# A change to a kernel

A Trainium2 kernel in Tile for eight cores. Each change is traced through the code before it is run; then its result is given, and at the end why.

## The inputs

From the reference program:

~~~python
kernel_name = 'mk_pixart_seq_d1_seqx_r4_5fe24f'
~~~

The reference program's inputs, by name, type and shape, before any split over the cores:

~~~text
x: bfloat16 [16, 256, 256]
cond_1024: bfloat16 [16, 256]
ctx_1024: bfloat16 [16, 256, 256]
L0_xcond_W_mod: bfloat16 [256, 1536]
L0_xcond_b_mod: bfloat16 [1536]
L0_xcond_W_qkv: bfloat16 [256, 768]
L0_xcond_b_qkv: bfloat16 [768]
L0_xcond_W_proj: bfloat16 [256, 256]
L0_xcond_b_proj: bfloat16 [256]
L0_xcond_W_qc: bfloat16 [256, 256]
L0_xcond_b_qc: bfloat16 [256]
L0_xcond_W_kvc: bfloat16 [256, 512]
L0_xcond_b_kvc: bfloat16 [512]
L0_xcond_W_cproj: bfloat16 [256, 256]
L0_xcond_b_cproj: bfloat16 [256]
L0_xcond_W_mlp1: bfloat16 [256, 1024]
L0_xcond_b_mlp1: bfloat16 [1024]
L0_xcond_W_mlp2: bfloat16 [1024, 256]
L0_xcond_b_mlp2: bfloat16 [256]
~~~

## The kernel

This version passes the check below.

~~~python
from concourse import mybir
from concourse.libnrt import PhysicalAddress
from concourse.masks import make_identity
from concourse.replica_groups import get_dma_mask_from_physical, logical_to_physical_core_id
ACT = mybir.ActivationFunctionType
ALU = mybir.AluOpType
BF = mybir.dt.bfloat16
F32 = mybir.dt.float32
EPS = 1e-6
W8 = ("core_a", "core_b", "hbm")
def input_shard_spec():
    return {
        "x": (W8, None, None),
        "cond_1024": (W8, None),
        "ctx_1024": (W8, None, None),
    }
def kernel(tc, ins, outs):
    nc = tc.nc
    out = outs[0]
    g = lambda n: ins["L0_xcond_" + n]
    with (
        tc.sbuf_pool(name="w", bufs=1) as wp,
        tc.psum_pool(name="ps", bufs=2) as pS,
        tc.psum_pool(name="pm", bufs=4) as pM,
    ):
        sb = lambda shape, dt, name: wp.tile(shape, dt, name=name)
        misc = lambda name, dt=F32: pM.tile([128, 512], dt, name=name, tag="M")
        xt = [sb([128, 2, 256], BF, f"x{b}") for b in range(2)]
        ct = [sb([128, 2, 256], BF, f"c{b}") for b in range(2)]
        rows = sb([32, 128], BF, "rows")
        brow = sb([1, 5, 256], BF, "brow")
        bgate = sb([1, 2, 256], BF, "bgate")
        wmod = sb([128, 2, 1536], BF, "wmod")
        wqkv = sb([128, 2, 768], BF, "wqkv")
        wproj = sb([128, 2, 256], BF, "wproj")
        wqc = sb([128, 2, 256], BF, "wqc")
        wkvc = sb([128, 2, 512], BF, "wkvc")
        wcproj = sb([128, 2, 256], BF, "wcproj")
        wm1 = sb([128, 2, 1024], BF, "wm1")
        wm2 = sb([128, 8, 256], BF, "wm2")
        kc = lambda w: w.rearrange("(k p) n -> p k n", p=128)
        tok = lambda t, b: t[b].rearrange("(p j) d -> p j d", j=2)
        vec = lambda v, lo, n: v[lo * 128:(lo + n) * 128].rearrange("(c p) -> c p", p=128)
        row = lambda v, lo: v[lo:lo + 256].unsqueeze(0)
        nc.scalar.preload_act_table_set("natural_log_exp_and_others")
        nc.sync.dma_start(out=xt[0][:], in_=tok(ins["x"], 0))
        nc.scalar.dma_start(out=rows[28:32, :], in_=ins["cond_1024"].rearrange("b (k p) -> (b k) p", p=128))
        nc.sync.dma_start(out=wmod[:, :, 0:512], in_=kc(g("W_mod"))[:, :, 0:512])
        nc.scalar.dma_start(out=rows[0:12, :], in_=vec(g("b_mod"), 0, 12))
        nc.gpsimd.dma_start(out=rows[12:16, :], in_=vec(g("b_qkv"), 0, 4))
        nc.gpsimd.dma_start(out=rows[16:18, :], in_=vec(g("b_qc"), 0, 2))
        nc.gpsimd.dma_start(out=rows[18:20, :], in_=vec(g("b_kvc"), 0, 2))
        nc.gpsimd.dma_start(out=rows[20:28, :], in_=vec(g("b_mlp1"), 0, 8))
        nc.sync.dma_start(out=wqkv[:], in_=kc(g("W_qkv")))
        nc.sync.dma_start(out=xt[1][:], in_=tok(ins["x"], 1))
        nc.scalar.dma_start(out=ct[0][:], in_=tok(ins["ctx_1024"], 0))
        nc.sync.dma_start(out=wkvc[:], in_=kc(g("W_kvc")))
        nc.sync.dma_start(out=wmod[:, :, 512:768], in_=kc(g("W_mod"))[:, :, 512:768])
        nc.sync.dma_start(out=wproj[:], in_=kc(g("W_proj")))
        for i, (nm, lo) in enumerate([("b_qkv", 512), ("b_proj", 0), ("b_kvc", 256), ("b_cproj", 0), ("b_mlp2", 0)]):
            nc.gpsimd.dma_start(out=brow[:, i, :], in_=row(g(nm), lo))
        nc.gpsimd.dma_start(out=bgate[:, 0, :], in_=row(g("b_mod"), 512))
        nc.gpsimd.dma_start(out=bgate[:, 1, :], in_=row(g("b_mod"), 1280))
        nc.sync.dma_start(out=wqc[:], in_=kc(g("W_qc")))
        nc.sync.dma_start(out=ct[1][:], in_=tok(ins["ctx_1024"], 1))
        nc.sync.dma_start(out=wcproj[:], in_=kc(g("W_cproj")))
        nc.sync.dma_start(out=wmod[:, :, 768:1536], in_=kc(g("W_mod"))[:, :, 768:1536])
        nc.sync.dma_start(out=wm1[:], in_=kc(g("W_mlp1")))
        nc.sync.dma_start(out=wm2[:], in_=kc(g("W_mlp2")))
        ident = sb([128, 128], BF, "ident")
        make_identity(nc, ident[:])
        ones = sb([1, 256], BF, "ones")
        nc.vector.memset(ones[:], 1.0)
        mhalf = sb([128, 2], F32, "mhalf")
        nc.vector.memset(mhalf[:], -0.5)
        epsb = sb([128, 1], F32, "epsb")
        nc.vector.memset(epsb[:], EPS)
        par = sb([128, 2], F32, "par")
        pm = misc("par_ps")
        nc.vector.memset(par[:], 0.0)
        idr = ident[:].rearrange("p (a e s) -> p a e s", e=2, s=16)
        for e in range(2):
            nc.vector.tensor_reduce(par[:, e:e + 1], idr[:, :, e, :], axis=mybir.AxisListType.XY, op=ALU.add)
        vaug = {}
        for b in range(2):
            for a in "sc":
                vaug[a, b] = sb([128, 2, 16, 17], BF, f"vaug{a}{b}")
                nc.gpsimd.memset(vaug[a, b][:, :, :, 16:17], 1.0)
        def stats(src, name, on_pool):
            st = sb([128, 2, 6], F32, name + "st")
            mv = sb([128, 2, 2], F32, name + "mv")
            rs = sb([128, 2], F32, name + "rs")
            for j in range(2):
                nc.vector.bn_stats(st[:, j, :], src[:, j, :])
                nc.vector.bn_aggr(mv[:, j, :], st[:, j, :])
            if on_pool:
                ve = sb([128, 2], F32, name + "ve")
                nc.vector.tensor_scalar(ve[:], mv[:, :, 1], EPS, None, ALU.add)
                nc.gpsimd.tensor_tensor(rs[:], ve[:], mhalf[:], ALU.pow)
            else:
                lv = sb([128, 2], F32, name + "lv")
                nc.scalar.activation(lv[:], mv[:, :, 1], ACT.Ln, bias=epsb[:])
                nc.scalar.activation(rs[:], lv[:], ACT.Exp, scale=-0.5)
            return mv, rs
        def norm_T(src, name, on_pool, scale=None, shift=None, eng=None):
            eng = eng or nc.vector
            mv, rs = stats(src, name, on_pool)
            xn = sb([128, 2, 256], BF, name + "xn")
            for j in range(2):
                nc.vector.tensor_scalar(xn[:, j, :], src[:, j, :], mv[:, j, 0:1], rs[:, j:j + 1], ALU.subtract, ALU.mult)
            xT = sb([128, 2, 256], BF, name + "xT")
            tp = misc(name + "tp", BF)
            tpv = tp[:].rearrange("p (c t) -> p c t", c=2)
            for c in range(2):
                for j in range(2):
                    nc.tensor.transpose(tpv[:, c, j * 128:(j + 1) * 128], xn[:, j, c * 128:(c + 1) * 128], ident[:])
            if scale is None:
                nc.vector.tensor_copy(xT[:], tpv)
            else:
                for c in range(2):
                    nc.vector.tensor_scalar(xT[:, c, :], tpv[:, c, :], scale(c), shift(c), ALU.mult, ALU.add)
            return xT
        def chan_proj(w, lo, xT, name):
            ps = misc(name)
            psv = ps[:].rearrange("p (m t) -> p m t", m=2)
            for m in range(2):
                for k in range(2):
                    nc.tensor.matmul(psv[:, m, :], lhsT=w[:, k, lo + m * 128: lo + (m + 1) * 128], rhs=xT[:, k, :], start=k == 0, stop=k == 1)
            return psv
        def tok_proj(w, lo, xT, bias, name, nk=2):
            ps = misc(name)
            psv = ps[:].rearrange("p (j d) -> p j d", j=2)
            for j in range(2):
                for k in range(nk):
                    nc.tensor.matmul(psv[:, j, :], lhsT=xT[:, k, j * 128:(j + 1) * 128], rhs=w[:, k, lo:lo + 256], start=k == 0, stop=False)
                nc.tensor.matmul(psv[:, j, :], lhsT=ones[:, 0:128], rhs=bias, start=False, stop=True)
            return psv
        def q_evac(psv, bcol, name):
            q = sb([128, 2, 256], BF, name)
            for m in range(2):
                nc.vector.tensor_scalar(q[:, m, :], psv[:, m, :], bcol(m), None, ALU.add)
            return q
        def k_evac(psv, bcol, name):
            k = sb([128, 2, 2, 256], BF, name)
            for m in range(2):
                for e in range(2):
                    nc.vector.tensor_scalar(k[:, m, e, :], psv[:, m, :], bcol(m), par[:, e:e + 1], ALU.add, ALU.mult)
            return k
        def v_evac(psv, va):
            nc.vector.tensor_copy(va[:, :, :, 0:16], psv.rearrange("p j (h d) -> p j h d", d=16))
        def attention(q, k, va, name):
            pv = [misc(f"{name}pv{t}") for t in range(2)]
            for c in range(2):
                for e in range(2):
                    for gp in range(2):
                        S = pS.tile([128, 2, 2, 256], F32, name=f"{name}S", tag="S")
                        for kk in range(2):
                            for u in range(2):
                                r = 32 * (2 * gp + u)
                                nc.tensor.matmul(S[:, u, kk, :], lhsT=k[r:r + 32, c, e, kk * 128:(kk + 1) * 128], rhs=q[r:r + 32, c, :], start=True, stop=True, tile_position=(r, 0))
                        P = wp.tile([128, 2, 2, 256], BF, name=f"{name}P", tag="P", bufs=8)
                        nc.scalar.activation(P[:], S[:], ACT.Exp, scale=0.25)
                        for u in range(2):
                            h = c * 8 + (2 * gp + u) * 2 + e
                            for t in range(2):
                                for kk in range(2):
                                    nc.tensor.matmul(pv[t][:, h * 17:h * 17 + 17], lhsT=P[:, u, kk, t * 128:(t + 1) * 128], rhs=va[:, kk, h, :], start=kk == 0, stop=kk == 1)
            o = sb([128, 2, 256], BF, name + "o")
            oT = sb([128, 2, 256], BF, name + "oT")
            tp = misc(name + "tp", BF)
            tpv = tp[:].rearrange("p (c t) -> p c t", c=2)
            for t in range(2):
                pvv = pv[t][:, 0:272].rearrange("p (h d) -> p h d", d=17)
                rec = sb([128, 16], F32, f"{name}rec{t}")
                nc.vector.reciprocal(rec[:], pvv[:, :, 16])
                nc.vector.tensor_tensor(o[:, t, :].rearrange("p (h d) -> p h d", d=16), pvv[:, :, 0:16], rec[:].unsqueeze(2).to_broadcast([128, 16, 16]), ALU.mult)
                for c in range(2):
                    nc.tensor.transpose(tpv[:, c, t * 128:(t + 1) * 128], o[:, t, c * 128:(c + 1) * 128], ident[:])
            nc.vector.tensor_copy(oT[:], tpv)
            return oT
        cols_ps = misc("cols_ps", BF)
        nc.tensor.transpose(cols_ps[:, 0:32], rows[:], ident[0:32, 0:32])
        cols = sb([128, 32], F32, "cols")
        nc.vector.tensor_copy(cols[:], cols_ps[:, 0:32])
        col = lambda i: cols[:, i:i + 1]
        cl = sb([128, 4], F32, "cl")
        ce = sb([128, 4], F32, "ce")
        sl = sb([128, 2, 2], BF, "sl")
        nc.vector.tensor_scalar(cl[:], cols[:, 28:32], -80.0, None, ALU.max)
        nc.scalar.activation(ce[:], cl[:], ACT.Exp, scale=-1.0)
        nc.vector.tensor_scalar(ce[:], ce[:], 1.0, None, ALU.add)
        nc.vector.reciprocal(ce[:], ce[:])
        nc.vector.tensor_tensor(sl[:].rearrange("p b k -> p (b k)"), ce[:], cols[:, 28:32], ALU.mult)
        mod = sb([128, 8, 2], F32, "mod")
        def mod_cols(i0, src0, name):
            ps = misc(name)
            for i in range(4):
                for k in range(2):
                    nc.tensor.matmul(ps[:, 2 * i:2 * i + 2], lhsT=wmod[:, k, (src0 + i) * 128:(src0 + i + 1) * 128], rhs=sl[:, :, k], start=k == 0, stop=k == 1)
            for i in range(4):
                nc.vector.tensor_scalar(mod[:, i0 + i, :], ps[:, 2 * i:2 * i + 2], col(src0 + i), 1.0 if i >= 2 else 0.0, ALU.add, ALU.add)
        sbc = sb([128, 2, 2, 128], BF, "sbc")
        def gate_bc(lo, bi, b, name):
            ps = misc(name)
            for k in range(2):
                nc.tensor.matmul(ps[:, 0:256], lhsT=sbc[:, b, k, :], rhs=wmod[:, k, lo:lo + 256], start=k == 0, stop=False)
            nc.tensor.matmul(ps[:, 0:256], lhsT=ones[:, 0:128], rhs=bgate[:, bi, :], start=False, stop=True)
            gt = sb([128, 256], BF, name + "s")
            nc.vector.tensor_copy(gt[:], ps[:, 0:256])
            return gt
        wpg, bpg, wm2g, bm2g = [], [], [], []
        def gate_a():
            for b in range(2):
                ga = gate_bc(512, 0, b, f"ga{b}")
                w = sb([128, 2, 256], BF, f"wpg{b}")
                for k in range(2):
                    nc.gpsimd.tensor_tensor(w[:, k, :], wproj[:, k, :], ga[:], ALU.mult)
                br = sb([1, 256], BF, f"bpg{b}")
                nc.gpsimd.tensor_tensor(br[:], brow[:, 1, :], ga[0:1, :], ALU.mult)
                wpg.append(w)
                bpg.append(br)
        def gate_m():
            for b in range(2):
                gm = gate_bc(1280, 1, b, f"gm{b}")
                w = sb([128, 8, 256], BF, f"wm2g{b}")
                for k in range(8):
                    nc.gpsimd.tensor_tensor(w[:, k, :], wm2[:, k, :], gm[:], ALU.mult)
                br = sb([1, 256], BF, f"bm2g{b}")
                nc.gpsimd.tensor_tensor(br[:], brow[:, 4, :], gm[0:1, :], ALU.mult)
                wm2g.append(w)
                bm2g.append(br)
        def self_prep(b):
            n = f"s{b}"
            xT = norm_T(xt[b], n, False, lambda c: mod[:, 2 + c, b:b + 1], lambda c: mod[:, c, b:b + 1])
            qp = chan_proj(wqkv, 0, xT, n + "qp")
            q = q_evac(qp, lambda m: col(12 + m), n + "q")
            kp = chan_proj(wqkv, 256, xT, n + "kp")
            k = k_evac(kp, lambda m: col(14 + m), n + "k")
            vp = tok_proj(wqkv, 512, xT, brow[:, 0, :], n + "vp")
            v_evac(vp, vaug["s", b])
            return q, k
        def ctx_prep(b):
            n = f"t{b}"
            cT = norm_T(ct[b], n, True)
            kp = chan_proj(wkvc, 0, cT, n + "kp")
            k = k_evac(kp, lambda m: col(18 + m), n + "k")
            vp = tok_proj(wkvc, 256, cT, brow[:, 2, :], n + "vp")
            v_evac(vp, vaug["c", b])
            return k
        def post_self(b, oT):
            n = f"u{b}"
            pp = tok_proj(wpg[b], 0, oT, bpg[b][:], n + "pp")
            x1 = sb([128, 2, 256], F32, n + "x1")
            nc.vector.tensor_tensor(x1[:], pp, xt[b][:], ALU.add)
            xT = norm_T(x1, n, True)
            qp = chan_proj(wqc, 0, xT, n + "qp")
            q = q_evac(qp, lambda m: col(16 + m), n + "q")
            return x1, q
        def post_cross(b, oT, x1):
            n = f"v{b}"
            pp = tok_proj(wcproj, 0, oT, brow[:, 3, :], n + "pp")
            x2 = sb([128, 2, 256], F32, n + "x2")
            nc.vector.tensor_tensor(x2[:], pp, x1[:], ALU.add)
            xT = norm_T(x2, n, True, lambda c: mod[:, 6 + c, b:b + 1], lambda c: mod[:, 4 + c, b:b + 1])
            return x2, xT
        def mlp(b, x2, xT, y):
            n = f"m{b}"
            hT = sb([128, 8, 256], BF, n + "h")
            for i in range(4):
                hp = chan_proj(wm1, 256 * i, xT, f"{n}hp{i}")
                for m in range(2):
                    nc.scalar.activation(hT[:, 2 * i + m, :], hp[:, m, :], ACT.Gelu_apprx_tanh, bias=col(20 + 2 * i + m))
            yp = tok_proj(wm2g[b], 0, hT, bm2g[b][:], n + "yp", nk=8)
            nc.vector.tensor_tensor(y, yp, x2[:], ALU.add)
        mod_cols(0, 0, "modA")
        q0, k0 = self_prep(0)
        oT0 = attention(q0, k0, vaug["s", 0], "as0")
        q1, k1 = self_prep(1)
        nc.vector.tensor_copy(sbc[:], sl[:].unsqueeze(3).to_broadcast([128, 2, 2, 128]))
        gate_a()
        oT1 = attention(q1, k1, vaug["s", 1], "as1")
        kc0 = ctx_prep(0)
        x10, qc0 = post_self(0, oT0)
        cT0 = attention(qc0, kc0, vaug["c", 0], "ac0")
        kc1 = ctx_prep(1)
        x11, qc1 = post_self(1, oT1)
        mod_cols(4, 6, "modM")
        gate_m()
        cT1 = attention(qc1, kc1, vaug["c", 1], "ac1")
        y = sb([128, 2, 2, 256], BF, "y")
        x20, mT0 = post_cross(0, cT0, x10)
        mlp(0, x20, mT0, y[:, 0])
        x21, mT1 = post_cross(1, cT1, x11)
        mlp(1, x21, mT1, y[:, 1])
        every = sb([128, 8, 1024], BF, "every")
        ov = out.rearrange("(r b) (p j) d -> p r b (j d)", r=8, p=128)
        ev = every[:].rearrange("p r (b f) -> p r b f", b=2)
        mine = y[:].rearrange("p b j d -> p (b j d)")
        with tc.collective(replica_groups=[list(range(8))], shared_outs=[every[:]], sems=7) as cc:
            for arm in tc.SwitchCoreId([mybir.EngineType.Pool, mybir.EngineType.SP]):
                r = arm.logical % 8
                phys = lambda i: PhysicalAddress.from_phys(logical_to_physical_core_id(arm.logical - r + i, arm.node_id_4))
                if r == 0:
                    cc.wait_entry_barrier(synchronizes=[])
                    nc.sync.dma_start(out=ov[:, 0], in_=y[:].rearrange("p b j d -> p b (j d)"))
                    for s in range(1, 8):
                        mask = get_dma_mask_from_physical(phys(s).phys, arm.pa.phys)
                        cc.wait_inc(cc.sems[s - 1], bin(mask).count("1"), acquire=[every[:, s]])
                        nc.sync.dma_start(out=ov[:, s], in_=ev[:, s])
                else:
                    dst = phys(0)
                    mask = get_dma_mask_from_physical(arm.pa.phys, dst.phys)
                    cc.remote_dma(every[:, r], mine, remote_sem=cc.sems[r - 1], pid=dst.pnc, routing_id=dst.rid, dma_engine_mask=mask)
~~~

## The check

Each version is built for the chip and then run in the instruction-level simulator with its race detector on. The run must end, and the outputs must be finite and agree with the reference within bounds. A version can fail by a data race, a semaphore race, a deadlock, NaN or inf, wrong values, a read of memory that it has not written, or a refusal by the build. The simulator fills memory that was never written with NaN and refuses most reads of bytes that still belong to an earlier tile. Tile gives a tile its slot at its first write; tiles of one tag take their slots in the order in which the code first writes them, while other ready work may be reordered; a deadlock over slots is found when the kernel is built. The race detector takes semaphore waits and drains, with what follows from them, as order. Queue order serves between TensorE's matmuls and transposes, except in the row-tile case below; on another engine it does not order a compute instruction's write after an earlier compute instruction's read, whatever the distance. It also counts as data races, when nothing orders them, two engines on one PSUM bank and 32-partition quadrant, reads included; two matmuls from different row tiles of one tiling mode into one bank and quadrant; and two Pool instructions in which different Q7 cores both read or both write the same 16 partitions, the cores being counted from each operand's start partition. A wait on an engine's compute instruction covers its earlier compute instructions. Most reads of SBUF or PSUM bytes last written under another tensor's name are refused, padding included.

## Change 1, to the kernel above

~~~diff
--- before.py
+++ after.py
@@ -4,9 +4,11 @@
 from concourse.replica_groups import get_dma_mask_from_physical, logical_to_physical_core_id
 ACT = mybir.ActivationFunctionType
 ALU = mybir.AluOpType
+AX = mybir.AxisListType
 BF = mybir.dt.bfloat16
 F32 = mybir.dt.float32
 EPS = 1e-6
+SAFE = 57600.0
 W8 = ("core_a", "core_b", "hbm")
 def input_shard_spec():
     return {
@@ -21,14 +23,22 @@
     with (
         tc.sbuf_pool(name="w", bufs=1) as wp,
         tc.psum_pool(name="ps", bufs=2) as pS,
-        tc.psum_pool(name="pm", bufs=4) as pM,
+        tc.psum_pool(name="pv", bufs=1) as pV,
+        tc.psum_pool(name="pm", bufs=1) as pM,
     ):
         sb = lambda shape, dt, name: wp.tile(shape, dt, name=name)
-        misc = lambda name, dt=F32: pM.tile([128, 512], dt, name=name, tag="M")
+        mbank = pM.tile([128, 2, 256], F32, name="mbank")
+        turn = [0]
+        def half(name):
+            turn[0] ^= 1
+            return mbank[:, turn[0], :]
+        halfb = lambda name: half(name).bitcast(BF)
+        big = lambda name: pS.tile([128, 3, 2, 256], F32, name=name, tag="S")
         xt = [sb([128, 2, 256], BF, f"x{b}") for b in range(2)]
         ct = [sb([128, 2, 256], BF, f"c{b}") for b in range(2)]
-        rows = sb([32, 128], BF, "rows")
-        brow = sb([1, 5, 256], BF, "brow")
+        rowsA = sb([22, 128], BF, "rowsA")
+        rowsB = sb([14, 128], BF, "rowsB")
+        brow = sb([1, 3, 256], BF, "brow")
         bgate = sb([1, 2, 256], BF, "bgate")
         wmod = sb([128, 2, 1536], BF, "wmod")
         wqkv = sb([128, 2, 768], BF, "wqkv")
@@ -40,58 +50,60 @@
         wm2 = sb([128, 8, 256], BF, "wm2")
         kc = lambda w: w.rearrange("(k p) n -> p k n", p=128)
         tok = lambda t, b: t[b].rearrange("(p j) d -> p j d", j=2)
-        vec = lambda v, lo, n: v[lo * 128:(lo + n) * 128].rearrange("(c p) -> c p", p=128)
+        vec = lambda v: v.rearrange("(c p) -> c p", p=128)
         row = lambda v, lo: v[lo:lo + 256].unsqueeze(0)
+        nc.sync.dma_start(out=xt[0][:], in_=tok(ins["x"], 0))
+        nc.scalar.dma_start(out=rowsA[0:4, :], in_=ins["cond_1024"].rearrange("b (k p) -> (b k) p", p=128))
         nc.scalar.preload_act_table_set("natural_log_exp_and_others")
-        nc.sync.dma_start(out=xt[0][:], in_=tok(ins["x"], 0))
-        nc.scalar.dma_start(out=rows[28:32, :], in_=ins["cond_1024"].rearrange("b (k p) -> (b k) p", p=128))
         nc.sync.dma_start(out=wmod[:, :, 0:512], in_=kc(g("W_mod"))[:, :, 0:512])
-        nc.scalar.dma_start(out=rows[0:12, :], in_=vec(g("b_mod"), 0, 12))
-        nc.gpsimd.dma_start(out=rows[12:16, :], in_=vec(g("b_qkv"), 0, 4))
-        nc.gpsimd.dma_start(out=rows[16:18, :], in_=vec(g("b_qc"), 0, 2))
-        nc.gpsimd.dma_start(out=rows[18:20, :], in_=vec(g("b_kvc"), 0, 2))
-        nc.gpsimd.dma_start(out=rows[20:28, :], in_=vec(g("b_mlp1"), 0, 8))
+        nc.scalar.dma_start(out=rowsA[4:16, :], in_=vec(g("b_mod")))
+        nc.scalar.dma_start(out=rowsA[16:22, :], in_=vec(g("b_qkv")))
         nc.sync.dma_start(out=wqkv[:], in_=kc(g("W_qkv")))
         nc.sync.dma_start(out=xt[1][:], in_=tok(ins["x"], 1))
-        nc.scalar.dma_start(out=ct[0][:], in_=tok(ins["ctx_1024"], 0))
-        nc.sync.dma_start(out=wkvc[:], in_=kc(g("W_kvc")))
+        nc.sync.dma_start(out=ct[0][:], in_=tok(ins["ctx_1024"], 0))
         nc.sync.dma_start(out=wmod[:, :, 512:768], in_=kc(g("W_mod"))[:, :, 512:768])
         nc.sync.dma_start(out=wproj[:], in_=kc(g("W_proj")))
-        for i, (nm, lo) in enumerate([("b_qkv", 512), ("b_proj", 0), ("b_kvc", 256), ("b_cproj", 0), ("b_mlp2", 0)]):
-            nc.gpsimd.dma_start(out=brow[:, i, :], in_=row(g(nm), lo))
-        nc.gpsimd.dma_start(out=bgate[:, 0, :], in_=row(g("b_mod"), 512))
-        nc.gpsimd.dma_start(out=bgate[:, 1, :], in_=row(g("b_mod"), 1280))
+        nc.sync.dma_start(out=wkvc[:], in_=kc(g("W_kvc")))
+        nc.sync.dma_start(out=ct[1][:], in_=tok(ins["ctx_1024"], 1))
         nc.sync.dma_start(out=wqc[:], in_=kc(g("W_qc")))
-        nc.sync.dma_start(out=ct[1][:], in_=tok(ins["ctx_1024"], 1))
         nc.sync.dma_start(out=wcproj[:], in_=kc(g("W_cproj")))
         nc.sync.dma_start(out=wmod[:, :, 768:1536], in_=kc(g("W_mod"))[:, :, 768:1536])
         nc.sync.dma_start(out=wm1[:], in_=kc(g("W_mlp1")))
         nc.sync.dma_start(out=wm2[:], in_=kc(g("W_mlp2")))
         ident = sb([128, 128], BF, "ident")
         make_identity(nc, ident[:])
+        nc.gpsimd.dma_start(out=bgate[:, 0, :], in_=row(g("b_mod"), 512))
+        nc.gpsimd.dma_start(out=brow[:, 0, :], in_=row(g("b_proj"), 0))
+        nc.gpsimd.dma_start(out=rowsB[0:2, :], in_=vec(g("b_qc")))
+        nc.gpsimd.dma_start(out=rowsB[2:6, :], in_=vec(g("b_kvc")))
+        nc.gpsimd.dma_start(out=rowsB[6:14, :], in_=vec(g("b_mlp1")))
+        nc.gpsimd.dma_start(out=brow[:, 1, :], in_=row(g("b_cproj"), 0))
+        nc.gpsimd.dma_start(out=bgate[:, 1, :], in_=row(g("b_mod"), 1280))
+        nc.gpsimd.dma_start(out=brow[:, 2, :], in_=row(g("b_mlp2"), 0))
         ones = sb([1, 256], BF, "ones")
         nc.vector.memset(ones[:], 1.0)
         mhalf = sb([128, 2], F32, "mhalf")
         nc.vector.memset(mhalf[:], -0.5)
         epsb = sb([128, 1], F32, "epsb")
         nc.vector.memset(epsb[:], EPS)
+        vaug = {}
+        for a in "sc":
+            for b in range(2):
+                vaug[a, b] = sb([128, 2, 16, 17], BF, f"vaug{a}{b}")
+                nc.vector.memset(vaug[a, b][:, :, :, 16:17], 1.0)
+        blk8 = sb([128, 8], BF, "blk8")
         par = sb([128, 2], F32, "par")
-        pm = misc("par_ps")
-        nc.vector.memset(par[:], 0.0)
-        idr = ident[:].rearrange("p (a e s) -> p a e s", e=2, s=16)
-        for e in range(2):
-            nc.vector.tensor_reduce(par[:, e:e + 1], idr[:, :, e, :], axis=mybir.AxisListType.XY, op=ALU.add)
-        vaug = {}
-        for b in range(2):
-            for a in "sc":
-                vaug[a, b] = sb([128, 2, 16, 17], BF, f"vaug{a}{b}")
-                nc.gpsimd.memset(vaug[a, b][:, :, :, 16:17], 1.0)
+        with nc.allow_low_precision("sums of 0/1 entries"):
+            nc.vector.tensor_reduce(blk8[:], ident[:].rearrange("p (h s) -> p h s", s=16), axis=AX.X, op=ALU.add)
+        nc.vector.tensor_reduce(par[:], blk8[:].rearrange("p (a e) -> p e a", e=2), axis=AX.X, op=ALU.add)
+        rmin = sb([1, 4], F32, "rmin")
         def stats(src, name, on_pool):
             st = sb([128, 2, 6], F32, name + "st")
             mv = sb([128, 2, 2], F32, name + "mv")
             rs = sb([128, 2], F32, name + "rs")
             for j in range(2):
                 nc.vector.bn_stats(st[:, j, :], src[:, j, :])
+            for j in range(2):
                 nc.vector.bn_aggr(mv[:, j, :], st[:, j, :])
             if on_pool:
                 ve = sb([128, 2], F32, name + "ve")
@@ -102,196 +114,294 @@
                 nc.scalar.activation(lv[:], mv[:, :, 1], ACT.Ln, bias=epsb[:])
                 nc.scalar.activation(rs[:], lv[:], ACT.Exp, scale=-0.5)
             return mv, rs
-        def norm_T(src, name, on_pool, scale=None, shift=None, eng=None):
-            eng = eng or nc.vector
+        def norm_T(src, name, xT, on_pool, eng, mod_b=None):
             mv, rs = stats(src, name, on_pool)
             xn = sb([128, 2, 256], BF, name + "xn")
             for j in range(2):
-                nc.vector.tensor_scalar(xn[:, j, :], src[:, j, :], mv[:, j, 0:1], rs[:, j:j + 1], ALU.subtract, ALU.mult)
-            xT = sb([128, 2, 256], BF, name + "xT")
-            tp = misc(name + "tp", BF)
-            tpv = tp[:].rearrange("p (c t) -> p c t", c=2)
+                eng.tensor_scalar(xn[:, j, :], src[:, j, :], mv[:, j, 0:1], rs[:, j:j + 1], ALU.subtract, ALU.mult)
+            yield
+            tp = halfb(name + "tp")
+            tpv = tp.rearrange("p (c t) -> p c t", c=2)
             for c in range(2):
                 for j in range(2):
                     nc.tensor.transpose(tpv[:, c, j * 128:(j + 1) * 128], xn[:, j, c * 128:(c + 1) * 128], ident[:])
-            if scale is None:
+            if mod_b is None:
                 nc.vector.tensor_copy(xT[:], tpv)
             else:
+                i0, b = mod_b
                 for c in range(2):
-                    nc.vector.tensor_scalar(xT[:, c, :], tpv[:, c, :], scale(c), shift(c), ALU.mult, ALU.add)
-            return xT
-        def chan_proj(w, lo, xT, name):
-            ps = misc(name)
-            psv = ps[:].rearrange("p (m t) -> p m t", m=2)
+                    nc.vector.tensor_scalar(xT[:, c, :], tpv[:, c, :], mod[:, i0 + 2 + c, b:b + 1], mod[:, i0 + c, b:b + 1], ALU.mult, ALU.add)
+            yield
+        def chan_mm(ps, w, lo, xT):
+            for k in range(2):
+                nc.tensor.matmul(ps, lhsT=w[:, k, lo:lo + 128], rhs=xT[:, k, :], start=k == 0, stop=k == 1)
+        def tok_mm(ps, w, lo, xT, j, bias, nk=2):
+            for k in range(nk):
+                nc.tensor.matmul(ps, lhsT=xT[:, k, j * 128:(j + 1) * 128], rhs=w[:, k, lo:lo + 256], start=k == 0, stop=bias is None and k == nk - 1)
+            if bias is not None:
+                nc.tensor.matmul(ps, lhsT=ones[:, 0:128], rhs=bias, start=False, stop=True)
+        def bias_evac(dst, ps, bcol, on_act):
+            if on_act:
+                nc.scalar.activation(dst, ps, ACT.Identity, bias=bcol)
+            else:
+                nc.vector.tensor_scalar(dst, ps, bcol, None, ALU.add)
+        def make_q(w, lo, xT, bcol, q, n, on_act=False):
             for m in range(2):
-                for k in range(2):
-                    nc.tensor.matmul(psv[:, m, :], lhsT=w[:, k, lo + m * 128: lo + (m + 1) * 128], rhs=xT[:, k, :], start=k == 0, stop=k == 1)
-            return psv
-        def tok_proj(w, lo, xT, bias, name, nk=2):
-            ps = misc(name)
-            psv = ps[:].rearrange("p (j d) -> p j d", j=2)
-            for j in range(2):
-                for k in range(nk):
-                    nc.tensor.matmul(psv[:, j, :], lhsT=xT[:, k, j * 128:(j + 1) * 128], rhs=w[:, k, lo:lo + 256], start=k == 0, stop=False)
-                nc.tensor.matmul(psv[:, j, :], lhsT=ones[:, 0:128], rhs=bias, start=False, stop=True)
-            return psv
-        def q_evac(psv, bcol, name):
-            q = sb([128, 2, 256], BF, name)
-            for m in range(2):
-                nc.vector.tensor_scalar(q[:, m, :], psv[:, m, :], bcol(m), None, ALU.add)
-            return q
-        def k_evac(psv, bcol, name):
-            k = sb([128, 2, 2, 256], BF, name)
-            for m in range(2):
-                for e in range(2):
-                    nc.vector.tensor_scalar(k[:, m, e, :], psv[:, m, :], bcol(m), par[:, e:e + 1], ALU.add, ALU.mult)
-            return k
-        def v_evac(psv, va):
-            nc.vector.tensor_copy(va[:, :, :, 0:16], psv.rearrange("p j (h d) -> p j h d", d=16))
-        def attention(q, k, va, name):
-            pv = [misc(f"{name}pv{t}") for t in range(2)]
-            for c in range(2):
-                for e in range(2):
-                    for gp in range(2):
-                        S = pS.tile([128, 2, 2, 256], F32, name=f"{name}S", tag="S")
-                        for kk in range(2):
-                            for u in range(2):
-                                r = 32 * (2 * gp + u)
-                                nc.tensor.matmul(S[:, u, kk, :], lhsT=k[r:r + 32, c, e, kk * 128:(kk + 1) * 128], rhs=q[r:r + 32, c, :], start=True, stop=True, tile_position=(r, 0))
-                        P = wp.tile([128, 2, 2, 256], BF, name=f"{name}P", tag="P", bufs=8)
-                        nc.scalar.activation(P[:], S[:], ACT.Exp, scale=0.25)
-                        for u in range(2):
-                            h = c * 8 + (2 * gp + u) * 2 + e
-                            for t in range(2):
-                                for kk in range(2):
-                                    nc.tensor.matmul(pv[t][:, h * 17:h * 17 + 17], lhsT=P[:, u, kk, t * 128:(t + 1) * 128], rhs=va[:, kk, h, :], start=kk == 0, stop=kk == 1)
-            o = sb([128, 2, 256], BF, name + "o")
-            oT = sb([128, 2, 256], BF, name + "oT")
-            tp = misc(name + "tp", BF)
-            tpv = tp[:].rearrange("p (c t) -> p c t", c=2)
-            for t in range(2):
-                pvv = pv[t][:, 0:272].rearrange("p (h d) -> p h d", d=17)
-                rec = sb([128, 16], F32, f"{name}rec{t}")
-                nc.vector.reciprocal(rec[:], pvv[:, :, 16])
-                nc.vector.tensor_tensor(o[:, t, :].rearrange("p (h d) -> p h d", d=16), pvv[:, :, 0:16], rec[:].unsqueeze(2).to_broadcast([128, 16, 16]), ALU.mult)
-                for c in range(2):
-                    nc.tensor.transpose(tpv[:, c, t * 128:(t + 1) * 128], o[:, t, c * 128:(c + 1) * 128], ident[:])
-            nc.vector.tensor_copy(oT[:], tpv)
-            return oT
-        cols_ps = misc("cols_ps", BF)
-        nc.tensor.transpose(cols_ps[:, 0:32], rows[:], ident[0:32, 0:32])
-        cols = sb([128, 32], F32, "cols")
-        nc.vector.tensor_copy(cols[:], cols_ps[:, 0:32])
-        col = lambda i: cols[:, i:i + 1]
-        cl = sb([128, 4], F32, "cl")
-        ce = sb([128, 4], F32, "ce")
+                ps = half(f"{n}qp{m}")
+                chan_mm(ps[:], w, lo + m * 128, xT)
+                bias_evac(q[:, m, :], ps[:], bcol(m), on_act)
+                yield
+        def make_v(w, lo, xT, va, n, on_act=False):
+            for j in range(2):
+                ps = half(f"{n}vp{j}")
+                tok_mm(ps[:], w, lo, xT, j, None)
+                src = ps.rearrange("p (h d) -> p h d", d=16)
+                if on_act:
+                    nc.scalar.copy(va[:, j, :, 0:16], src)
+                else:
+                    nc.vector.tensor_copy(va[:, j, :, 0:16], src)
+                yield
+        def norms(t, n, eng):
+            sq = sb([128, 2, 256], BF, n + "sq")
+            eng.tensor_tensor(sq[:], t[:], t[:], ALU.mult)
+            yield
+            ps = half(n + "np")
+            for i in range(4):
+                c, tt = i // 2, i % 2
+                nc.tensor.matmul(ps[:, i * 8:i * 8 + 8], lhsT=sq[:, c, tt * 128:(tt + 1) * 128], rhs=blk8[:], start=True, stop=True)
+            mx = sb([128, 1], BF, n + "mx")
+            nc.vector.tensor_reduce(mx[:], ps[:, 0:32], axis=AX.X, op=ALU.max)
+            yield
+            pr = half(n + "pr")
+            nc.tensor.matmul(pr[0:1, 0:128], lhsT=mx[:], rhs=ident[:], start=True, stop=True)
+            m1 = sb([1, 1], F32, n + "m1")
+            nc.vector.tensor_reduce(m1[:], pr[0:1, 0:128], axis=AX.X, op=ALU.max)
+            res[n] = m1
+            yield
+        res = {}
+        def guard_r(n, ai, qn, kn):
+            t = sb([1, 2], F32, n + "t")
+            rb = sb([1, 1], BF, n + "rb")
+            nc.vector.tensor_scalar(t[:, 0:1], res[qn][:], res[kn][:], 1e-30, ALU.mult, ALU.max)
+            nc.vector.reciprocal(t[:, 1:2], t[:, 0:1])
+            nc.vector.tensor_scalar(rmin[:, ai:ai + 1], t[:, 1:2], SAFE, 1.0, ALU.mult, ALU.min)
+            nc.vector.tensor_copy(rb[:], rmin[:, ai:ai + 1])
+            ps = half(n + "rp")
+            nc.tensor.matmul(ps[:, 0:1], lhsT=ones[:, 0:128], rhs=rb[:], start=True, stop=True)
+            pr = sb([128, 2], F32, n + "parr")
+            nc.vector.tensor_tensor(pr[:], par[:], ps[:, 0:1].to_broadcast([128, 2]), ALU.mult)
+            res[n] = pr
+            yield
+        def mask_k(k, kf, scale, eng, on_act=False):
+            for e in range(2):
+                if e == 1 and on_act:
+                    nc.scalar.activation(k[:, :, e, :], kf[:], ACT.Copy, scale=scale[:, e:e + 1])
+                else:
+                    eng.tensor_scalar(k[:, :, e, :], kf[:], scale[:, e:e + 1], None, ALU.mult)
+            yield
+        colsA = sb([128, 22], F32, "colsA")
+        colsB = sb([128, 14], F32, "colsB")
         sl = sb([128, 2, 2], BF, "sl")
-        nc.vector.tensor_scalar(cl[:], cols[:, 28:32], -80.0, None, ALU.max)
-        nc.scalar.activation(ce[:], cl[:], ACT.Exp, scale=-1.0)
-        nc.vector.tensor_scalar(ce[:], ce[:], 1.0, None, ALU.add)
-        nc.vector.reciprocal(ce[:], ce[:])
-        nc.vector.tensor_tensor(sl[:].rearrange("p b k -> p (b k)"), ce[:], cols[:, 28:32], ALU.mult)
         mod = sb([128, 8, 2], F32, "mod")
+        cA = lambda i: colsA[:, i:i + 1]
+        cB = lambda i: colsB[:, i:i + 1]
         def mod_cols(i0, src0, name):
-            ps = misc(name)
+            ps = half(name)
             for i in range(4):
                 for k in range(2):
                     nc.tensor.matmul(ps[:, 2 * i:2 * i + 2], lhsT=wmod[:, k, (src0 + i) * 128:(src0 + i + 1) * 128], rhs=sl[:, :, k], start=k == 0, stop=k == 1)
             for i in range(4):
-                nc.vector.tensor_scalar(mod[:, i0 + i, :], ps[:, 2 * i:2 * i + 2], col(src0 + i), 1.0 if i >= 2 else 0.0, ALU.add, ALU.add)
+                nc.vector.tensor_scalar(mod[:, i0 + i, :], ps[:, 2 * i:2 * i + 2], cA(4 + src0 + i), 1.0 if i >= 2 else 0.0, ALU.add, ALU.add)
+        def cond_path():
+            ps = halfb("colsA_ps")
+            nc.tensor.transpose(ps[:, 0:22], rowsA[:], ident[0:22, 0:22])
+            nc.vector.tensor_copy(colsA[:], ps[:, 0:22])
+            cl = sb([128, 4], F32, "cl")
+            ce = sb([128, 4], F32, "ce")
+            nc.vector.tensor_scalar(cl[:], colsA[:, 0:4], -80.0, None, ALU.max)
+            nc.scalar.activation(ce[:], cl[:], ACT.Exp, scale=-1.0)
+            nc.vector.tensor_scalar(ce[:], ce[:], 1.0, None, ALU.add)
+            nc.vector.reciprocal(ce[:], ce[:])
+            nc.vector.tensor_tensor(sl[:].rearrange("p b k -> p (b k)"), ce[:], colsA[:, 0:4], ALU.mult)
+            mod_cols(0, 0, "modA")
+        def colsB_path():
+            ps = halfb("colsB_ps")
+            nc.tensor.transpose(ps[:, 0:14], rowsB[:], ident[0:14, 0:14])
+            nc.vector.tensor_copy(colsB[:], ps[:, 0:14])
+            yield
         sbc = sb([128, 2, 2, 128], BF, "sbc")
-        def gate_bc(lo, bi, b, name):
-            ps = misc(name)
+        def sbc_path():
+            nc.gpsimd.tensor_copy(sbc[:], sl[:].unsqueeze(3).to_broadcast([128, 2, 2, 128]))
+            yield
+        wpg = [sb([128, 2, 256], BF, f"wpg{b}") for b in range(2)]
+        wm2g = [sb([128, 8, 256], BF, f"wm2g{b}") for b in range(2)]
+        bpg = [sb([1, 256], BF, f"bpg{b}") for b in range(2)]
+        bm2g = [sb([1, 256], BF, f"bm2g{b}") for b in range(2)]
+        def gate(b, lo, bi, w, wg, nk, bi2, bg_row, n):
+            ps = half(n)
             for k in range(2):
-                nc.tensor.matmul(ps[:, 0:256], lhsT=sbc[:, b, k, :], rhs=wmod[:, k, lo:lo + 256], start=k == 0, stop=False)
-            nc.tensor.matmul(ps[:, 0:256], lhsT=ones[:, 0:128], rhs=bgate[:, bi, :], start=False, stop=True)
-            gt = sb([128, 256], BF, name + "s")
-            nc.vector.tensor_copy(gt[:], ps[:, 0:256])
-            return gt
-        wpg, bpg, wm2g, bm2g = [], [], [], []
-        def gate_a():
-            for b in range(2):
-                ga = gate_bc(512, 0, b, f"ga{b}")
-                w = sb([128, 2, 256], BF, f"wpg{b}")
-                for k in range(2):
-                    nc.gpsimd.tensor_tensor(w[:, k, :], wproj[:, k, :], ga[:], ALU.mult)
-                br = sb([1, 256], BF, f"bpg{b}")
-                nc.gpsimd.tensor_tensor(br[:], brow[:, 1, :], ga[0:1, :], ALU.mult)
-                wpg.append(w)
-                bpg.append(br)
-        def gate_m():
-            for b in range(2):
-                gm = gate_bc(1280, 1, b, f"gm{b}")
-                w = sb([128, 8, 256], BF, f"wm2g{b}")
-                for k in range(8):
-                    nc.gpsimd.tensor_tensor(w[:, k, :], wm2[:, k, :], gm[:], ALU.mult)
-                br = sb([1, 256], BF, f"bm2g{b}")
-                nc.gpsimd.tensor_tensor(br[:], brow[:, 4, :], gm[0:1, :], ALU.mult)
-                wm2g.append(w)
-                bm2g.append(br)
+                nc.tensor.matmul(ps[:], lhsT=sbc[:, b, k, :], rhs=wmod[:, k, lo:lo + 256], start=k == 0, stop=False)
+            nc.tensor.matmul(ps[:], lhsT=ones[:, 0:128], rhs=bgate[:, bi, :], start=False, stop=True)
+            gt = sb([128, 256], BF, n + "s")
+            nc.vector.tensor_copy(gt[:], ps[:])
+            for k in range(nk):
+                nc.gpsimd.tensor_tensor(wg[:, k, :], w[:, k, :], gt[:], ALU.mult)
+            nc.gpsimd.tensor_tensor(bg_row[:], brow[:, bi2, :], gt[0:1, :], ALU.mult)
+            yield
+        T = {}
+        for b in range(2):
+            for nm in ("sx", "tx", "ux", "vx", "sq", "skf", "cq", "ckf"):
+                T[nm, b] = sb([128, 2, 256], BF, f"{nm}{b}")
+            for nm in ("sk", "ck"):
+                T[nm, b] = sb([128, 2, 2, 256], BF, f"{nm}{b}")
+            for nm in ("so", "co"):
+                T[nm, b] = sb([128, 2, 256], BF, f"{nm}{b}")
+                T[nm + "t", b] = sb([128, 2, 256], BF, f"{nm}t{b}")
+            for nm in ("x1", "x2"):
+                T[nm, b] = sb([128, 2, 256], F32, f"{nm}{b}")
         def self_prep(b):
             n = f"s{b}"
-            xT = norm_T(xt[b], n, False, lambda c: mod[:, 2 + c, b:b + 1], lambda c: mod[:, c, b:b + 1])
-            qp = chan_proj(wqkv, 0, xT, n + "qp")
-            q = q_evac(qp, lambda m: col(12 + m), n + "q")
-            kp = chan_proj(wqkv, 256, xT, n + "kp")
-            k = k_evac(kp, lambda m: col(14 + m), n + "k")
-            vp = tok_proj(wqkv, 512, xT, brow[:, 0, :], n + "vp")
-            v_evac(vp, vaug["s", b])
-            return q, k
+            a = b == 0
+            yield from norm_T(xt[b], n, T["sx", b], not a, nc.vector if a else nc.gpsimd, (0, b))
+            yield from make_q(wqkv, 0, T["sx", b], lambda m: cA(16 + m), T["sq", b], n, a)
+            yield from make_q(wqkv, 256, T["sx", b], lambda m: cA(18 + m), T["skf", b], n + "k", a)
+            yield from norms(T["sq", b], n + "nq", nc.vector)
+            yield from norms(T["skf", b], n + "nk", nc.vector)
+            yield from guard_r(n + "g", b, n + "nq", n + "nk")
+            yield from mask_k(T["sk", b], T["skf", b], res[n + "g"], nc.vector if a else nc.gpsimd, a)
+            yield from make_v(wqkv, 512, T["sx", b], vaug["s", b], n, a)
         def ctx_prep(b):
             n = f"t{b}"
-            cT = norm_T(ct[b], n, True)
-            kp = chan_proj(wkvc, 0, cT, n + "kp")
-            k = k_evac(kp, lambda m: col(18 + m), n + "k")
-            vp = tok_proj(wkvc, 256, cT, brow[:, 2, :], n + "vp")
-            v_evac(vp, vaug["c", b])
-            return k
-        def post_self(b, oT):
+            yield from norm_T(ct[b], n, T["tx", b], True, nc.gpsimd)
+            yield from make_q(wkvc, 0, T["tx", b], lambda m: cB(2 + m), T["ckf", b], n)
+            yield from make_v(wkvc, 256, T["tx", b], vaug["c", b], n)
+            yield from norms(T["ckf", b], n + "nk", nc.gpsimd)
+        def post_self(b):
             n = f"u{b}"
-            pp = tok_proj(wpg[b], 0, oT, bpg[b][:], n + "pp")
-            x1 = sb([128, 2, 256], F32, n + "x1")
-            nc.vector.tensor_tensor(x1[:], pp, xt[b][:], ALU.add)
-            xT = norm_T(x1, n, True)
-            qp = chan_proj(wqc, 0, xT, n + "qp")
-            q = q_evac(qp, lambda m: col(16 + m), n + "q")
-            return x1, q
-        def post_cross(b, oT, x1):
+            while ("s", b, 1) not in done:
+                yield
+            for j in range(2):
+                ps = half(f"{n}pp{j}")
+                tok_mm(ps[:], wpg[b], 0, T["sot", b], j, bpg[b][:])
+                nc.vector.tensor_tensor(T["x1", b][:, j, :], ps[:], xt[b][:, j, :], ALU.add)
+                yield
+            yield from norm_T(T["x1", b], n, T["ux", b], True, nc.vector)
+            yield from make_q(wqc, 0, T["ux", b], lambda m: cB(m), T["cq", b], n)
+            yield from norms(T["cq", b], n + "nq", nc.vector)
+            yield from guard_r(n + "g", 2 + b, n + "nq", f"t{b}nk")
+            yield from mask_k(T["ck", b], T["ckf", b], res[n + "g"], nc.gpsimd)
+        def post_cross(b):
             n = f"v{b}"
-            pp = tok_proj(wcproj, 0, oT, brow[:, 3, :], n + "pp")
-            x2 = sb([128, 2, 256], F32, n + "x2")
-            nc.vector.tensor_tensor(x2[:], pp, x1[:], ALU.add)
-            xT = norm_T(x2, n, True, lambda c: mod[:, 6 + c, b:b + 1], lambda c: mod[:, 4 + c, b:b + 1])
-            return x2, xT
-        def mlp(b, x2, xT, y):
-            n = f"m{b}"
-            hT = sb([128, 8, 256], BF, n + "h")
-            for i in range(4):
-                hp = chan_proj(wm1, 256 * i, xT, f"{n}hp{i}")
-                for m in range(2):
-                    nc.scalar.activation(hT[:, 2 * i + m, :], hp[:, m, :], ACT.Gelu_apprx_tanh, bias=col(20 + 2 * i + m))
-            yp = tok_proj(wm2g[b], 0, hT, bm2g[b][:], n + "yp", nk=8)
-            nc.vector.tensor_tensor(y, yp, x2[:], ALU.add)
-        mod_cols(0, 0, "modA")
-        q0, k0 = self_prep(0)
-        oT0 = attention(q0, k0, vaug["s", 0], "as0")
-        q1, k1 = self_prep(1)
-        nc.vector.tensor_copy(sbc[:], sl[:].unsqueeze(3).to_broadcast([128, 2, 2, 128]))
-        gate_a()
-        oT1 = attention(q1, k1, vaug["s", 1], "as1")
-        kc0 = ctx_prep(0)
-        x10, qc0 = post_self(0, oT0)
-        cT0 = attention(qc0, kc0, vaug["c", 0], "ac0")
-        kc1 = ctx_prep(1)
-        x11, qc1 = post_self(1, oT1)
-        mod_cols(4, 6, "modM")
-        gate_m()
-        cT1 = attention(qc1, kc1, vaug["c", 1], "ac1")
+            while ("c", b, 1) not in done:
+                yield
+            for j in range(2):
+                ps = half(f"{n}pp{j}")
+                tok_mm(ps[:], wcproj, 0, T["cot", b], j, brow[:, 1, :])
+                nc.vector.tensor_tensor(T["x2", b][:, j, :], ps[:], T["x1", b][:, j, :], ALU.add)
+                yield
+            yield from norm_T(T["x2", b], n, T["vx", b], True, nc.vector, (4, b))
+        def finish_chunk(a, b, c, pv):
+            n = f"f{a}{b}{c}"
+            o = T[a + "o", b]
+            pvv = pv[:, 0:272].rearrange("p (t h d) -> p t h d", t=2, d=17)
+            rec = sb([128, 2, 8], F32, n + "rec")
+            nc.vector.reciprocal(rec[:], pvv[:, :, :, 16])
+            nc.vector.tensor_tensor(
+                o[:, :, c * 128:(c + 1) * 128].rearrange("p t (h d) -> p t h d", d=16),
+                pvv[:, :, :, 0:16], rec[:].unsqueeze(3).to_broadcast([128, 2, 8, 16]), ALU.mult)
+            yield
+            tp = halfb(n + "tp")
+            for t in range(2):
+                nc.tensor.transpose(tp[:, t * 128:(t + 1) * 128], o[:, t, c * 128:(c + 1) * 128], ident[:])
+            bcol = cA(20 + c) if a == "s" else cB(4 + c)
+            nc.vector.tensor_scalar(T[a + "ot", b][:, c, :], tp[:, 0:256], bcol, None, ALU.add)
+            yield
+        def chain(*gens):
+            for x in gens:
+                yield from x
+        def weave(*gens):
+            gens = list(gens)
+            while gens:
+                for x in list(gens):
+                    if next(x, "end") == "end":
+                        gens.remove(x)
+                    else:
+                        yield
+        def drain(x):
+            for _ in x:
+                pass
+        order = [("s", 0), ("s", 1), ("c", 0), ("c", 1)]
+        units = [(a, b, c, e, gr) for a, b in order for c in range(2) for e in range(2) for gr in range(4)]
+        tiles = [units[i:i + 3] for i in range(0, len(units), 3)]
+        bg_for = {
+            ("s", 0): lambda: weave(chain(self_prep(1)), chain(sbc_path(), colsB_path(), gate(0, 512, 0, wproj, wpg[0], 2, 0, bpg[0], "ga0"), gate(1, 512, 0, wproj, wpg[1], 2, 0, bpg[1], "ga1"))),
+            ("s", 1): lambda: weave(post_self(0), ctx_prep(0)),
+            ("c", 0): lambda: weave(post_self(1), chain(ctx_prep(1), late_mod(), gate(0, 1280, 1, wm2, wm2g[0], 8, 2, bm2g[0], "gm0"), gate(1, 1280, 1, wm2, wm2g[1], 8, 2, bm2g[1], "gm1"))),
+            ("c", 1): lambda: post_cross(0),
+        }
+        def late_mod():
+            mod_cols(4, 6, "modM")
+            yield
+        pvt = {}
+        done = set()
+        pend = []
+        def do_pv(us, P):
+            for u, (a, b, c, e, gr) in enumerate(us):
+                hl = gr * 2 + e
+                if (a, b, c) not in pvt:
+                    pvt[a, b, c] = [pV.tile([128, 512], F32, name=f"pv{a}{b}{c}", tag="V"), 0]
+                pv = pvt[a, b, c][0]
+                for t in range(2):
+                    for kk in range(2):
+                        nc.tensor.matmul(pv[:, t * 136 + hl * 17:t * 136 + hl * 17 + 17], lhsT=P[:, u, kk, t * 128:(t + 1) * 128], rhs=vaug[a, b][:, kk, c * 8 + hl, :], start=kk == 0, stop=kk == 1)
+                pvt[a, b, c][1] += 1
+                if pvt[a, b, c][1] == 8:
+                    drain(finish_chunk(a, b, c, pv))
+                    done.add((a, b, c))
+        cond_path()
+        drain(self_prep(0))
+        bg = bg_for["s", 0]()
+        cur = ("s", 0)
+        for i, us in enumerate(tiles):
+            S = big("S")
+            for kk in range(2):
+                for u, (a, b, c, e, gr) in enumerate(us):
+                    r = 32 * gr
+                    nc.tensor.matmul(S[:, u, kk, :], lhsT=T[a + "k", b][r:r + 32, c, e, kk * 128:(kk + 1) * 128], rhs=T[a + "q", b][r:r + 32, c, :], start=True, stop=True, tile_position=(r, 0))
+            P = wp.tile([128, 3, 2, 256], BF, name="P", tag="P", bufs=6)
+            nc.scalar.activation(P[:, 0:len(us)], S[:, 0:len(us)], ACT.Exp, scale=0.25)
+            pend.append((us, P))
+            if len(pend) > 1:
+                do_pv(*pend.pop(0))
+            nxt = tiles[i + 1][-1][:2] if i + 1 < len(tiles) else None
+            if nxt != cur and nxt is not None:
+                drain(bg)
+                while pend:
+                    do_pv(*pend.pop(0))
+                cur = nxt
+                bg = bg_for[cur]()
+            else:
+                for _ in range(5):
+                    next(bg, None)
+        while pend:
+            do_pv(*pend.pop(0))
+        drain(bg)
         y = sb([128, 2, 2, 256], BF, "y")
-        x20, mT0 = post_cross(0, cT0, x10)
-        mlp(0, x20, mT0, y[:, 0])
-        x21, mT1 = post_cross(1, cT1, x11)
-        mlp(1, x21, mT1, y[:, 1])
+        hT = [sb([128, 8, 256], BF, f"hT{b}") for b in range(2)]
+        def mlp(b):
+            for i0, n in ((0, 6), (6, 2)):
+                S = big(f"h{b}{i0}")
+                for i in range(n):
+                    ps = S[:, i // 2, i % 2, :]
+                    chan_mm(ps, wm1, (i0 + i) * 128, T["vx", b])
+                    nc.scalar.activation(hT[b][:, i0 + i, :], ps, ACT.Gelu_apprx_tanh, bias=cB(6 + i0 + i))
+            for j in range(2):
+                ps = half(f"y{b}{j}")
+                tok_mm(ps[:], wm2g[b], 0, hT[b], j, bm2g[b][:], nk=8)
+                nc.vector.tensor_tensor(y[:, b, j, :], ps[:], T["x2", b][:, j, :], ALU.add)
+        drain(post_cross(1))
+        mlp(0)
+        mlp(1)
         every = sb([128, 8, 1024], BF, "every")
         ov = out.rearrange("(r b) (p j) d -> p r b (j d)", r=8, p=128)
         ev = every[:].rearrange("p r (b f) -> p r b f", b=2)
~~~

### Trace

1. Hunks in order.
- Constants: `AX`, `SAFE`.
- PSUM: the four-slot "M" pool goes. `mbank` arrives (one tile, two halves taken in turn), with pool `pV` and three-bank S tiles.
- `rows` splits into `rowsA[22]` and `rowsB[14]`; `brow` shrinks to 3 rows; DMAs are reordered.
- `blk8` and a rebuilt `par`; the `vaug` ones move to Vector.
- Helpers become generators that use `half`; `norms`, `guard_r` and `mask_k` are new.
- The attention loop runs over 64 units in tiles of three, with background generators. The MLP uses S tiles.
- The collective is unchanged.

2. PSUM space. S is 3·2·256·4 = 6144 B, or 3 banks, times 2 bufs = 6. `pV` takes 1 and `mbank` takes 2·256·4 = 2048 B = 1. The total is 8 of 8.

3. Does `start=True` in one half of `mbank` break a group in the other? The Trainium skill's PSUM page says `first_mm` clears the bits of the whole bank in the written quadrants, so an open group would lose its sum. `chan_mm`, `tok_mm`, `gate` and `mod_cols` each emit start to stop with no yield inside. Groups are thus contiguous in the code, and all go to one tile, where same-bank TensorE accesses keep queue order. A finished half keeps its data, since only bits are cleared. No open group meets another `start`.

4. Is a half overwritten before its reader? `turn[0] ^= 1` returns to the same half two calls later, in the same tile, so the read is a tracked access. Tile also orders a TensorE write against a Vector or Scalar read of the other half of that bank.

5. Row tiles. `S[:, u, kk, :]`: one u is 512 fp32, exactly one bank, and one u has one `gr`, hence one row tile for both kk. Tile 0 has gr 0,1,2 in banks 0,1,2. Tile 1 has gr 3,0,1 in the other slot. Tile 2 reuses slot 0 after the Exp has read it. In `mbank`, the short-K matmuls (22, 14, 1 rows) all start at partition 0, so no two different row tiles of one mode meet there.

6. `pV`, one slot. Columns reach 136+7·17+17 = 272, within 512. Groups are kk pairs and close at once. At count 8, `finish_chunk` is emitted inside the loop over u, before the next chunk's tile is written: in tile 2 (units 6,7,8), unit 7 finishes chunk 0, then unit 8 opens chunk 1. The new write waits for reads already emitted, so there is no cycle.

7. Loop boundaries. At i=4, `tiles[5][-1]` is unit 17, ("s",1), so `self_prep(1)` is drained and units up to 14 are flushed. Tile 5 holds 15,16,17; its `sk`/`sq` of b=1 exist by then. Does `post_self(0)` spin for ever in a drain? At i=6 `do_pv` of tile 5 handles unit 15, sets ("s",0,1), and the drain comes only at i=9. Tile 10 (30,31,32) has `ck`/`cq` of b=0, drained at i=9. Then ("s",1,1) is set at i=11 and the drain comes at i=15. At i=15 `pend` is flushed too, so ("c",0,1) is set before `post_cross(0)` starts. Tile 21 has one unit; `S[:, 0:1]` and `P[:, 0:1]` read only what was written. `post_cross(1)` follows the last flush.

8. `res[f"t{b}nk"]` before it is set? `post_self` reaches `guard_r` on its tenth productive step (2+2+2+3, then guard). `ctx_prep` sets the entry on its ninth (2+2+2+3). `post_self` goes first in each round, so nine context steps precede its tenth. It also spins at least once. The lookup is satisfied.

9. Rows. `rowsA`: cond 0–3, b_mod 4–15, b_qkv 16–21. `cA(4+src0+i)`, `cA(16+m)`, `cA(18+m)` and `cA(20+c)` match. `rowsB`: b_qc 0–1, b_kvc 2–5, b_mlp1 6–13; `cB(m)`, `cB(2+m)`, `cB(4+c)` and `cB(6+i)` match. Every transposed row is written, and the counts 22 and 14 are even; by the skill's PSUM page an odd count in a 2-byte transpose zeroes the half-word after the last element. `brow` indices 0, 1, 2 are b_proj, b_cproj, b_mlp2, as used.

10. Values. The v bias moves after normalisation; softmax weights sum to one, so the sum is equal. `blk8[p,h]` is 1 for p//16 = h; `par[:,e]` sums over a, the parity mask. `guard_r` gives r = min(1, 57600/(max|q|²·max|k|²)). It is exactly 1, bf16 included, while the product stays at or below 57600, that is while the bound on the scaled logit is at most 60. The drawn weights are not printed, but layernormed inputs make larger products unlikely. `mx` in bf16 affects only this guard.

11. Legality. Pool operands (`xn`, `sq`, `sbc`, `mask_k`, gates) are all SBUF and start at partition 0, so Q7 shares align. Vector's `pr` has one PSUM input. ScalarE `Identity` with a column bias and `Copy` with a column scale read fp32 columns; the skill lists copy and identity as filler in every table set. `mx` is a bf16 `max` reduction outside `allow_low_precision`. A maximum accumulates nothing; the builder's exact test is not printed.

12. First writes and names. `vaug` gets 0:16 from `make_v` and column 16 from the memset. `sk`/`ck` get both e. `hT` gets all eight rows from (0,6) and (6,2). `x10`, `x11` do not clash with `x0`, `x1`; the `norms` names carry nq/nk suffixes. SBUF comes to about 150 KiB, far below the limit.

13. MLP. Two groups share a bank of S in sequence; the Gelu read of one half and the write of the next are same-tile, same-bank accesses that Tile orders.

14. Weighing. No certain fault appears. The riskiest new access is the shared `mbank`, closed by contiguous start-to-stop groups within one tracked tile. Residual risk lies in the build's view of the bf16 `max` and in an unusually large guard product. The forecast is a pass.

Verdict before the run: it passes the check (chance of passing: 76 in 100).

### Result

The version passed the check.

## Why change 1 passed

A near version read memory that it had not written, or went out of bounds:

~~~text
concourse.bass_interp.WorkerFailure: Worker process crashed during simulation: 1 (exit code 1), 2 (exit code 1), 3 (exit code 1), 4 (exit code 1), 5 (exit code 1), 6 (exit code 1), 7 (exit code 1), 8 (exit code 1)
Worker 1 raised RuntimeError: Attempt to read data for sbuf tensor sot0_197 (id: 57) accessed memory that's uninitialized
(The other workers' errors are in this exception's `raised`, and on stderr.)
~~~

From that version to this one:

~~~diff
--- before.py
+++ after.py
@@ -279,4 +279,6 @@
         def post_self(b):
             n = f"u{b}"
+            while ("s", b, 1) not in done:
+                yield
             for j in range(2):
                 ps = half(f"{n}pp{j}")
@@ -291,4 +293,6 @@
         def post_cross(b):
             n = f"v{b}"
+            while ("c", b, 1) not in done:
+                yield
             for j in range(2):
                 ps = half(f"{n}pp{j}")
@@ -340,4 +344,5 @@
             yield
         pvt = {}
+        done = set()
         pend = []
         def do_pv(us, P):
@@ -353,4 +358,5 @@
                 if pvt[a, b, c][1] == 8:
                     drain(finish_chunk(a, b, c, pv))
+                    done.add((a, b, c))
         cond_path()
         drain(self_prep(0))
~~~

The place most easily broken is `post_self(0)`, whose `tok_mm` reads both `k` halves of `T["sot", 0]`. The c=1 half is written only by `finish_chunk`, when the chunk's eighth unit, unit 15, goes through `do_pv`.

The switch to ("s", 1) comes at i=4, because tile 5 (units 15, 16, 17) ends in ("s", 1). The flush of `pend` there covers units up to 14 only. At i=5 tile 5 is merely appended to `pend`, and the background generator advances five steps. At i=6 `do_pv` handles unit 15.

Without the loop, `post_self(0)` issues its projection at i=5, before the write of that half is traced. Tile takes dependencies from the accesses in traced order, so it cannot tie that read to a later write. The near version's message, a read of uninitialized `sot0_197`, reports this; it does not name the reading instruction, but the projection matmuls of `post_self(0)` are the only reads of `T["sot", 0]` in the code.

Here `while ("s", b, 1) not in done:` holds the generator, and `done.add((a, b, c))` follows `drain(finish_chunk(a, b, c, pv))`. The loop ends because the flag is set at i=6, before the next drain at i=9. The deciding rule comes from the code and the message: the write must be traced before the read.

On a chip. No chip run of this version is shown, and a pass in the simulator leaves that open.

The trace in hindsight. Step 7 decided it: its tile and unit numbers recount correctly, and it showed that the flag is set before the next drain. It treated the wait only as a possible endless spin, though, and did not say that without it the c=1 half of `sot` would be read unwritten; step 14 ranked `mbank` as riskiest instead.



Step 10 rested on weights that are not printed, and step 11 on an unprinted builder test. The result settles both for this run: the bf16 `max` outside `allow_low_precision` was accepted, and the guard did not spoil the values.

To carry over. When a kernel's work is cut into tiles that straddle phase boundaries and consumers run as interleaved generators, find the trip that traces the last producer write and check that the consumer's first read is traced after it, and that any flag it spins on is set before a drain.
